# A change to a kernel

A Trainium2 kernel in Tile for eight cores. Each change is traced through the code before it is run; then its result is given, and at the end why.

## The inputs

From the reference program:

~~~python
kernel_name = 'mk_flamingo_gated_d1_seqx_r8_05314f'
~~~

The reference program's inputs, by name, type and shape, before any split over the cores:

~~~text
x: bfloat16 [8, 56, 128]
ctx_1024: bfloat16 [8, 1500, 128]
g_xattn: bfloat16 [1]
g_ffn: bfloat16 [1]
L0_xattn_w_q: bfloat16 [128, 1024]
L0_xattn_w_k: bfloat16 [128, 1024]
L0_xattn_w_v: bfloat16 [128, 1024]
L0_xattn_w_o: bfloat16 [1024, 128]
L0_ffn_router_w: bfloat16 [128, 14]
L0_ffn_rms_w: bfloat16 [14, 128]
L0_ffn_w1: bfloat16 [14, 128, 256]
L0_ffn_w2: bfloat16 [14, 256, 128]
L0_ffn_rms_w_s: bfloat16 [2, 128]
L0_ffn_w1_s: bfloat16 [2, 128, 256]
L0_ffn_w2_s: bfloat16 [2, 256, 128]
~~~

## The kernel

This version passes the check below.

~~~python
import concourse.bass as bass
import concourse.tile as tile
from concourse import mybir
F32 = mybir.dt.float32
BF16 = mybir.dt.bfloat16
ACT = mybir.ActivationFunctionType
ALU = mybir.AluOpType
AX = mybir.AxisListType
ET = mybir.EngineType
T = 56
D = 128
E_R = 14
E_S = 2
EPS_LN = 1e-5
EPS_RMS = 1.1920929e-07
EPS_GATE = 1e-9
def input_shard_spec():
    core = ("core_a", "core_b", "hbm")
    return {"x": (core, None, None), "ctx_1024": (core, None, None)}
def kernel(tc, ins, outs):
    nc = tc.nc
    with nc.allow_low_precision(reason="bf16 operands of matmuls"):
        with tc.sbuf_pool(name="sb", bufs=1) as sb, tc.psum_pool(name="ps", bufs=1) as ps:
            with tc.manual_schedule(engines={ET.PE, ET.Activation, ET.DVE, ET.SP}):
                _body(tc, nc, ins, outs[0], sb, ps)
def _body(tc, nc, ins, out, sb, ps):
    def st(shape, dt, name):
        return sb.tile(shape, dt, name=name)
    V, S, G, PE = nc.vector, nc.scalar, nc.gpsimd, nc.tensor
    x = st([T, D], BF16, "x")
    ctx = st([T, D], BF16, "ctx")
    wq = [st([D, 512], BF16, f"wq{c}") for c in range(2)]
    wk = [st([D, 512], BF16, f"wk{c}") for c in range(2)]
    wv = st([D, 1024], BF16, "wv")
    wo = st([D, 8, D], BF16, "wo")
    w1 = [st([D, 4, 256], BF16, f"w1_{i}") for i in range(4)]
    w2 = [st([D, 4, 256], BF16, f"w2_{i}") for i in range(4)]
    W1, W2 = ins["L0_ffn_w1"], ins["L0_ffn_w2"]
    W1S, W2S = ins["L0_ffn_w1_s"], ins["L0_ffn_w2_s"]
    nc.sync.dma_start(out=x[:], in_=ins["x"][0, :, :])
    nc.sync.dma_start(out=ctx[:], in_=ins["ctx_1024"][0, 0:T, :])
    for c in range(2):
        cs = slice(512 * c, 512 * c + 512)
        nc.sync.dma_start(out=wk[c][:], in_=ins["L0_xattn_w_k"][:, cs])
        nc.sync.dma_start(out=wq[c][:], in_=ins["L0_xattn_w_q"][:, cs])
    nc.sync.dma_start(out=wv[:], in_=ins["L0_xattn_w_v"][:, :])
    nc.sync.dma_start(out=wo[:], in_=ins["L0_xattn_w_o"][:, :].rearrange("(c p) d -> p c d", p=D))
    for i in range(4):
        if i == 0:
            nc.sync.dma_start(out=w1[0][:, 0:2], in_=W1S[:, :, :].rearrange("e d f -> d e f"))
            nc.sync.dma_start(out=w1[0][:, 2:4], in_=W1[0:2, :, :].rearrange("e d f -> d e f"))
        else:
            a = 4 * i - 2
            nc.sync.dma_start(out=w1[i][:], in_=W1[a:a + 4, :, :].rearrange("e d f -> d e f"))
    for i in range(4):
        if i == 0:
            nc.sync.dma_start(out=w2[0][:, 0:2], in_=W2S[:, :, :].rearrange("e (p c) d -> p e (c d)", c=2))
            nc.sync.dma_start(out=w2[0][:, 2:4], in_=W2[0:2, :, :].rearrange("e (p c) d -> p e (c d)", c=2))
        else:
            a = 4 * i - 2
            nc.sync.dma_start(out=w2[i][:], in_=W2[a:a + 4, :, :].rearrange("e (p c) d -> p e (c d)", c=2))
    S.preload_act_table_set("natural_log_exp_and_others")
    identf = st([D, D], F32, "identf")
    G.memset(identf[:], 0.0)
    G.affine_select(out=identf[:], in_=identf[:], compare_op=ALU.not_equal, fill=1.0,
                    base=0, pattern=[[-1, D]], channel_multiplier=1)
    rmsw = st([16, D], BF16, "rmsw")
    rw = st([D, E_R], BF16, "rw")
    gb = st([T, 2], BF16, "gb")
    G.dma_start(out=gb[:, 0:1], in_=ins["g_xattn"][:].unsqueeze(0).to_broadcast([T, 1]))
    G.dma_start(out=gb[:, 1:2], in_=ins["g_ffn"][:].unsqueeze(0).to_broadcast([T, 1]))
    mask = st([T, 2, 64], BF16, "mask")
    G.memset(mask[:], 0.0)
    G.affine_select(out=mask[:], in_=mask[:], compare_op=ALU.is_ge, fill=-100.0,
                    base=0, pattern=[[0, 2], [-1, 64]], channel_multiplier=1)
    G.dma_start(out=rmsw[0:2, :], in_=ins["L0_ffn_rms_w_s"][:, :])
    G.dma_start(out=rmsw[2:16, :], in_=ins["L0_ffn_rms_w"][:, :])
    G.dma_start(out=rw[:], in_=ins["L0_ffn_router_w"][:, :])
    cst = st([T, 4], F32, "cst")
    e12 = EPS_LN * EPS_RMS / (1.0 + EPS_RMS)
    for j, v in enumerate((EPS_LN, e12)):
        V.memset(cst[:, j:j + 1], v)
    eps1, eps12 = cst[:, 0:1], cst[:, 1:2]
    bones = st([D, 2], BF16, "bones")
    V.memset(bones[:], 0.0)
    V.memset(bones[0:64, 0:1], 1.0)
    V.memset(bones[64:128, 1:2], 1.0)
    kz = [st([D, 4, 2, 64], BF16, f"k{c}") for c in range(2)]
    vbd = st([D, 8, 2, 64], BF16, "vbd")
    for c in range(2):
        V.memset(kz[c][:].rearrange("p a b c -> p (a b c)").bitcast(F32), 0.0)
    ident = st([D, D], BF16, "ident")
    V.tensor_copy(ident[:], identf[:])
    i56 = ident[0:T, 0:T]
    i56f = identf[0:T, 0:T]
    i8f = st([T, T], F32, "i8f")
    V.tensor_scalar(i8f[:], i56f, 0.125, None, ALU.mult)
    i100 = st([T, T], BF16, "i100")
    V.tensor_scalar(i100[:], i56f, 100.0, None, ALU.mult)
    V.memset(vbd[:].rearrange("p a b c -> p (a b c)").bitcast(F32), 0.0)
    def stats(src, name):
        s6 = st([T, 6], F32, name + "6")
        mv = st([T, 2], F32, name + "mv")
        V.bn_stats(s6[:], src)
        V.bn_aggr(mv[:], s6[:])
        return mv
    def rsqrt(var, eps, name):
        l = st([T, 1], F32, name + "l")
        r = st([T, 1], F32, name + "r")
        S.activation(l[:], var, ACT.Ln, bias=eps)
        S.activation(r[:], l[:], ACT.Exp, scale=-0.5)
        return r
    def mtile(shape, dt, name, bufs=2):
        return ps.tile(shape, dt, name=name, tag="m", bufs=bufs)
    mv1 = stats(x[:], "s1")
    xc = st([T, D], BF16, "xc")
    V.tensor_scalar(xc[:], x[:], mv1[:, 0:1], None, ALU.subtract)
    r1 = rsqrt(mv1[:, 1:2], eps1, "r1")
    ctp = mtile([D, T], BF16, "ctp")
    PE.transpose(ctp[:], ctx[:], i56)
    ct = st([D, T], BF16, "ct")
    S.copy(ct[:], ctp[:])
    xtp = mtile([D, T], BF16, "xtp")
    PE.transpose(xtp[:], xc[:], i56)
    xt = st([D, T], BF16, "xt")
    V.tensor_copy(xt[:], xtp[:])
    rbp = mtile([D, T], F32, "rbp")
    PE.matmul(rbp[:], r1[:].to_broadcast([T, D]), i8f[:], start=True, stop=True)
    rbs = st([D, T], F32, "rbs")
    V.tensor_copy(rbs[:], rbp[:])
    sA, sT = [], []
    for c in range(2):
        s = ps.tile([T, 8, T], F32, name=f"s{c}", tag="s", bufs=2)
        sA.append(s)
        t = ps.tile([D, 4, T], F32, name=f"st{c}", tag="t", bufs=2)
        sT.append(t)
    def masks(c):
        PE.matmul(sA[c][:], i100[:], mask[:, 0:1, 0:T].to_broadcast([T, 8, T]), start=True, stop=False)
        PE.matmul(sT[c][:], mask[:].rearrange("q a k -> q (a k)"),
                  i100[:, None, :].to_broadcast([T, 4, T]), start=True, stop=False)
    masks(0)
    masks(1)
    q = [st([D, 4, T], BF16, f"q{c}") for c in range(2)]
    def proj(c):
        kp = ps.tile([D, 4, T], F32, name=f"kp{c}", tag="p", bufs=2)
        for p in range(4):
            PE.matmul(kp[:, p, :], wk[c][:, p * D:(p + 1) * D], ct[:], start=True, stop=True)
        S.copy(kz[c][0:64, :, 0, 0:T], kp[0:64])
        if c == 0:
            V.tensor_copy(kz[c][64:128, :, 1, 0:T], kp[64:128])
        else:
            S.copy(kz[c][64:128, :, 1, 0:T], kp[64:128])
        qp = ps.tile([D, 4, T], F32, name=f"qp{c}", tag="p", bufs=2)
        for p in range(4):
            PE.matmul(qp[:, p, :], wq[c][:, p * D:(p + 1) * D], xt[:], start=True, stop=True)
        V.tensor_tensor(q[c][:], qp[:], rbs[:, None, :].to_broadcast([D, 4, T]), ALU.mult)
    def scores(c):
        for p in range(4):
            PE.matmul(sA[c][:, 2 * p:2 * p + 2, :], q[c][:, p, :], kz[c][:, p, :, 0:T],
                      start=False, stop=(p == 3))
    def scores_t(c):
        for p in range(4):
            PE.matmul(sT[c][:, p, :], kz[c][:, p], q[c][:, p, :], start=False, stop=False)
    nm, e, pn = [None] * 2, [None] * 2, [None] * 2
    def negmax(c):
        nm[c] = st([T, 8], BF16, f"nm{c}")
        V.tensor_reduce(nm[c][:], sA[c][:], axis=AX.X, op=ALU.max, negate=True)
    def add_max(c):
        for a in range(2):
            for p in range(4):
                PE.matmul(sT[c][64 * a:64 * a + 64, p, :], nm[c][:, 2 * p + a:2 * p + a + 1].to_broadcast([T, 64]),
                          i56, start=False, stop=(p == 3))
    def expo(c):
        e[c] = st([D, 4, T], BF16, f"e{c}")
        S.activation(e[c][:], sT[c][:], ACT.Exp)
    def norm1(c):
        z = mtile([T, 8], F32, f"z{c}")
        for j in range(4):
            PE.matmul(z[:, 2 * j:2 * j + 2], e[c][:, j, :], bones[:], start=True, stop=True)
        r = st([T, 8], BF16, f"r{c}")
        V.reciprocal(r[:], z[:])
        return r
    def norm2(c, r):
        rb = ps.tile([D, 4, T], F32, name=f"rb{c}", tag="s", bufs=2)
        for a in range(2):
            for p in range(4):
                PE.matmul(rb[64 * a:64 * a + 64, p, :], r[:, 2 * p + a:2 * p + a + 1].to_broadcast([T, 64]), i56,
                          start=True, stop=True)
        pn[c] = st([D, 4, T], BF16, f"pn{c}")
        V.tensor_tensor(pn[c][:], e[c][:], rb[:], ALU.mult)
    proj(0)
    proj(1)
    scores(0)
    negmax(0)
    scores_t(0)
    scores(1)
    negmax(1)
    scores_t(1)
    add_max(0)
    expo(0)
    vp = ps.tile([D, 8, T], F32, name="vp", tag="p", bufs=2)
    for p in range(8):
        PE.matmul(vp[:, p, :], wv[:, p * D:(p + 1) * D], ct[:], start=True, stop=True)
    add_max(1)
    expo(1)
    r_0 = norm1(0)
    norm2(0, r_0)
    tg = st([T, 2], F32, "tg")
    eg = st([T, 2], F32, "eg")
    S.copy(vbd[0:64, :, 0, 0:T], vp[0:64])
    S.copy(vbd[64:128, :, 1, 0:T], vp[64:128])
    S.activation(eg[:], gb[:], ACT.Exp, scale=2.0)
    r_1 = norm1(1)
    norm2(1, r_1)
    V.tensor_scalar(eg[:], eg[:], 1.0, None, ALU.add)
    V.reciprocal(eg[:], eg[:])
    V.tensor_scalar(tg[:], eg[:], -2.0, 1.0, ALU.mult, ALU.add)
    u = st([D, 8, D], BF16, "u")
    for c in range(2):
        up = ps.tile([D, 4, D], F32, name=f"up{c}", tag="p", bufs=2)
        for j in range(4):
            PE.matmul(up[:, j, :], vbd[:, 4 * c + j], wo[:, 4 * c + j, :], start=True, stop=True)
        if c == 0:
            S.copy(u[:, 0:4, :], up[:])
        else:
            V.tensor_copy(u[:, 4:8, :], up[:])
    o = ps.tile([T, D], F32, name="o", tag="s", bufs=2)
    for p in range(8):
        PE.matmul(o[:], pn[p // 4][:, p % 4, :], u[:, p, :], start=(p == 0), stop=(p == 7))
    x2 = st([T, D], F32, "x2")
    V.scalar_tensor_tensor(x2[:], o[:], tg[:, 0:1], x[:], ALU.mult, ALU.add)
    rtp = mtile([D, 16], BF16, "rtp")
    PE.transpose(rtp[:], rmsw[:], ident[0:16, 0:16])
    rt = st([D, 16], BF16, "rt")
    S.copy(rt[:], rtp[:])
    rwx = st([D, 16, T], BF16, "rwx")
    G.tensor_copy(rwx[:], rt[:].unsqueeze(2).to_broadcast([D, 16, T]))
    mv2 = stats(x2[:], "s2")
    xc2 = st([T, D], BF16, "xc2")
    V.tensor_scalar(xc2[:], x2[:], mv2[:, 0:1], None, ALU.subtract)
    rb_ = rsqrt(mv2[:, 1:2], eps12, "r2b")
    htp = mtile([D, T], BF16, "htp")
    PE.transpose(htp[:], xc2[:], i56)
    rbp2 = mtile([D, T], F32, "rbp2")
    PE.matmul(rbp2[:], rb_[:].to_broadcast([T, D]), i56f, start=True, stop=True)
    ra_ = rsqrt(mv2[:, 1:2], eps1, "r2a")
    S.preload_act_table_set("silu_and_others")
    xct = st([D, T], BF16, "xct")
    V.tensor_copy(xct[:], htp[:])
    ht = st([D, T], BF16, "ht")
    V.tensor_tensor(ht[:], xct[:], rbp2[:], ALU.mult)
    ys = st([D, 16, T], BF16, "ys")
    def scale_y(i):
        V.tensor_tensor(ys[:, 4 * i:4 * i + 4, :], ht[:, None, :].to_broadcast([D, 4, T]),
                        rwx[:, 4 * i:4 * i + 4, :], ALU.mult)
    scale_y(0)
    lp = mtile([T, E_R], F32, "lp")
    PE.matmul(lp[:], xct[:], rw[:], start=True, stop=True)
    m8 = st([T, 8], F32, "m8")
    V.max(m8[:], lp[:])
    scale_y(1)
    mid = st([T, 1], F32, "mid")
    V.tensor_scalar(mid[:], m8[:, 0:1], m8[:, 1:2], -0.5, ALU.add, ALU.mult)
    bm = st([T, 1], F32, "bm")
    V.tensor_scalar(bm[:], mid[:], ra_[:], None, ALU.mult)
    sel = st([T, E_R], F32, "sel")
    V.tensor_scalar(sel[:], lp[:], m8[:, 1:2], None, ALU.is_ge)
    dl = st([T, E_R], F32, "dl")
    V.tensor_scalar(dl[:], lp[:], m8[:, 0:1], ra_[:], ALU.subtract, ALU.mult)
    scale_y(2)
    scale_y(3)
    uu = st([T, E_R], F32, "uu")
    S.activation(uu[:], lp[:], ACT.Tanh, bias=bm[:], scale=ra_[:])
    th = st([T, E_R], F32, "th")
    S.activation(th[:], dl[:], ACT.Tanh, scale=0.5)
    me = st([T, E_R], BF16, "me")
    V.scalar_tensor_tensor(me[:], uu[:], 1.0, sel[:], ALU.add, ALU.mult)
    hs = []
    def ffn1(i):
        hp = ps.tile([D, 4, 2, T], F32, name=f"hp{i}", tag="p" if i < 2 else "t", bufs=2)
        for j in range(4):
            for c in range(2):
                PE.matmul(hp[:, j, c, :], w1[i][:, j, c::2], ys[:, 4 * i + j, :], start=True, stop=True)
        s = st([D, 4, 2, T], BF16, f"hs{i}")
        S.activation(s[:], hp[:], ACT.Silu)
        hs.append(s)
    gbc = [ps.tile([D, 8, T], F32, name=f"g{k}", tag="s", bufs=2) for k in range(2)]
    def gates(k):
        for ex_ in range(2, 16):
            if ex_ // 8 == k:
                PE.matmul(gbc[k][:, ex_ % 8, :], me[:, ex_ - 2:ex_ - 1].to_broadcast([T, D]), i56,
                          start=True, stop=True)
    ffn1(0)
    ffn1(1)
    gates(0)
    ffn1(2)
    gates(1)
    ffn1(3)
    op2 = ps.tile([T, 2, D], F32, name="op2", tag="m", bufs=2)
    for ex_ in range(2):
        for c in range(2):
            PE.matmul(op2[:, 0, :], hs[0][:, ex_, c, :], w2[0][:, ex_, c * D:(c + 1) * D],
                      start=(ex_ + c == 0), stop=(ex_ + c == 2))
    dn = st([T, E_R], F32, "dn")
    V.tensor_scalar(dn[:], th[:], -1.0, 1.0, ALU.mult, ALU.add)
    hg = []
    def gate(i):
        lo = 2 if i == 0 else 0
        g = st([D, 4, 2, T], BF16, f"hg{i}")
        gsrc = gbc[i // 2][:, 4 * (i % 2) + lo:4 * (i % 2) + 4, :]
        V.tensor_tensor(g[:, lo:], hs[i][:, lo:],
                        gsrc.unsqueeze(2).to_broadcast([D, 4 - lo, 2, T]), ALU.mult)
        hg.append(g)
    gate(0)
    V.reciprocal(dn[:], dn[:])
    gate(1)
    ex = st([T, E_R], F32, "ex")
    zz = st([T, 2], F32, "zz")
    V.scalar_tensor_tensor(ex[:], th[:], 1.0, dn[:], ALU.add, ALU.mult, accum_out=zz[:, 0:1])
    gate(2)
    junk = st([T, E_R], F32, "junk")
    V.scalar_tensor_tensor(junk[:], ex[:], 1.0, sel[:], ALU.mult, ALU.mult, accum_out=zz[:, 1:2])
    xs = st([T, D], F32, "xs")
    V.scalar_tensor_tensor(xs[:], op2[:, 0, :], tg[:, 1:2], x2[:], ALU.mult, ALU.add)
    gate(3)
    rd = st([T, 1], F32, "rd")
    V.tensor_scalar(rd[:], zz[:, 0:1], EPS_GATE, zz[:, 1:2], ALU.mult, ALU.add)
    V.reciprocal(rd[:], rd[:])
    rn = st([T, 1], F32, "rn")
    V.tensor_scalar(rn[:], zz[:, 1:2], tg[:, 1:2], 0.5, ALU.mult, ALU.mult)
    V.tensor_scalar(rd[:], rd[:], rn[:], None, ALU.mult)
    for ex_ in range(2, 16):
        for c in range(2):
            PE.matmul(op2[:, 1, :], hg[ex_ // 4][:, ex_ % 4, c, :], w2[ex_ // 4][:, ex_ % 4, c * D:(c + 1) * D],
                      start=(ex_ == 2 and c == 0), stop=(ex_ == 15 and c == 1))
    mine = st([T, D], BF16, "mine")
    V.scalar_tensor_tensor(mine[:], op2[:, 1, :], rd[:], xs[:], ALU.mult, ALU.add)
    every = st([T, 8, D], BF16, "every")
    with tc.collective(replica_groups=[list(range(8))], shared_outs=[every[:]], sems=1) as cc:
        (recv,) = cc.sems
        inc = cc.remote_dma_broadcast_einops(every[:], mine[:], remote_sem=recv, repeat="R p f -> S p R f")
        cc.wait_inc(recv, inc, acquire=[every[:]])
    nc.sync.dma_start(out=out[:, :, :].rearrange("r p f -> p r f"), in_=every[:])
~~~

## The check

Each version is built for the chip and then run in the instruction-level simulator with its race detector on. The run must end, and the outputs must be finite and agree with the reference within bounds. A version can fail by a data race, a semaphore race, a deadlock, NaN or inf, wrong values, a read of memory that it has not written, or a refusal by the build. The simulator fills memory that was never written with NaN and refuses most reads of bytes that still belong to an earlier tile. Tile gives a tile its slot at its first write; tiles of one tag take their slots in the order in which the code first writes them, while other ready work may be reordered; a deadlock over slots is found when the kernel is built. The race detector takes semaphore waits and drains, with what follows from them, as order. Queue order serves between TensorE's matmuls and transposes, except in the row-tile case below; on another engine it does not order a compute instruction's write after an earlier compute instruction's read, whatever the distance. It also counts as data races, when nothing orders them, two engines on one PSUM bank and 32-partition quadrant, reads included; two matmuls from different row tiles of one tiling mode into one bank and quadrant; and two Pool instructions in which different Q7 cores both read or both write the same 16 partitions, the cores being counted from each operand's start partition. A wait on an engine's compute instruction covers its earlier compute instructions. Most reads of SBUF or PSUM bytes last written under another tensor's name are refused, padding included.

## Change 1, to the kernel above

~~~diff
--- before.py
+++ after.py
@@ -61,23 +61,24 @@
             nc.sync.dma_start(out=w2[i][:], in_=W2[a:a + 4, :, :].rearrange("e (p c) d -> p e (c d)", c=2))
     S.preload_act_table_set("natural_log_exp_and_others")
     identf = st([D, D], F32, "identf")
-    G.memset(identf[:], 0.0)
-    G.affine_select(out=identf[:], in_=identf[:], compare_op=ALU.not_equal, fill=1.0,
-                    base=0, pattern=[[-1, D]], channel_multiplier=1)
+    mask = st([D, 2, 64], BF16, "mask")
     rmsw = st([16, D], BF16, "rmsw")
     rw = st([D, E_R], BF16, "rw")
     gb = st([T, 2], BF16, "gb")
-    G.dma_start(out=gb[:, 0:1], in_=ins["g_xattn"][:].unsqueeze(0).to_broadcast([T, 1]))
-    G.dma_start(out=gb[:, 1:2], in_=ins["g_ffn"][:].unsqueeze(0).to_broadcast([T, 1]))
-    mask = st([T, 2, 64], BF16, "mask")
-    G.memset(mask[:], 0.0)
-    G.affine_select(out=mask[:], in_=mask[:], compare_op=ALU.is_ge, fill=-100.0,
-                    base=0, pattern=[[0, 2], [-1, 64]], channel_multiplier=1)
-    G.dma_start(out=rmsw[0:2, :], in_=ins["L0_ffn_rms_w_s"][:, :])
-    G.dma_start(out=rmsw[2:16, :], in_=ins["L0_ffn_rms_w"][:, :])
-    G.dma_start(out=rw[:], in_=ins["L0_ffn_router_w"][:, :])
+    with tc.manual_schedule(engines={ET.Pool}):
+        G.memset(identf[:], 0.0)
+        G.affine_select(out=identf[:], in_=identf[:], compare_op=ALU.not_equal, fill=1.0,
+                        base=0, pattern=[[-1, D]], channel_multiplier=1)
+        G.affine_select(out=mask[:], in_=mask[:], compare_op=ALU.is_ge, fill=-100.0,
+                        base=0, pattern=[[0, 2], [-1, 64]], channel_multiplier=1)
+        G.dma_start(out=gb[:, 0:1], in_=ins["g_xattn"][:].unsqueeze(0).to_broadcast([T, 1]))
+        G.dma_start(out=gb[:, 1:2], in_=ins["g_ffn"][:].unsqueeze(0).to_broadcast([T, 1]))
+        G.dma_start(out=rmsw[0:2, :], in_=ins["L0_ffn_rms_w_s"][:, :])
+        G.dma_start(out=rmsw[2:16, :], in_=ins["L0_ffn_rms_w"][:, :])
+        G.dma_start(out=rw[:], in_=ins["L0_ffn_router_w"][:, :])
     cst = st([T, 4], F32, "cst")
     e12 = EPS_LN * EPS_RMS / (1.0 + EPS_RMS)
+    V.memset(mask[:].rearrange("p a b -> p (a b)").bitcast(F32), 0.0)
     for j, v in enumerate((EPS_LN, e12)):
         V.memset(cst[:, j:j + 1], v)
     eps1, eps12 = cst[:, 0:1], cst[:, 1:2]
@@ -87,69 +88,63 @@
     V.memset(bones[64:128, 1:2], 1.0)
     kz = [st([D, 4, 2, 64], BF16, f"k{c}") for c in range(2)]
     vbd = st([D, 8, 2, 64], BF16, "vbd")
+    i100 = st([D, T], BF16, "i100")
+    ident = st([D, D], BF16, "ident")
     for c in range(2):
         V.memset(kz[c][:].rearrange("p a b c -> p (a b c)").bitcast(F32), 0.0)
-    ident = st([D, D], BF16, "ident")
+    V.memset(vbd[:].rearrange("p a b c -> p (a b c)").bitcast(F32), 0.0)
+    i56f = identf[0:T, 0:T]
+    i56 = ident[0:T, 0:T]
+    i8f = st([T, T], F32, "i8f")
+    V.tensor_scalar(i100[:], identf[:, 0:T], 100.0, None, ALU.mult)
     V.tensor_copy(ident[:], identf[:])
-    i56 = ident[0:T, 0:T]
-    i56f = identf[0:T, 0:T]
-    i8f = st([T, T], F32, "i8f")
     V.tensor_scalar(i8f[:], i56f, 0.125, None, ALU.mult)
-    i100 = st([T, T], BF16, "i100")
-    V.tensor_scalar(i100[:], i56f, 100.0, None, ALU.mult)
-    V.memset(vbd[:].rearrange("p a b c -> p (a b c)").bitcast(F32), 0.0)
     def stats(src, name):
         s6 = st([T, 6], F32, name + "6")
         mv = st([T, 2], F32, name + "mv")
         V.bn_stats(s6[:], src)
         V.bn_aggr(mv[:], s6[:])
         return mv
-    def rsqrt(var, eps, name):
+    def rsqrt(var, eps, name, dt=F32):
         l = st([T, 1], F32, name + "l")
-        r = st([T, 1], F32, name + "r")
+        r = st([T, 1], dt, name + "r")
         S.activation(l[:], var, ACT.Ln, bias=eps)
         S.activation(r[:], l[:], ACT.Exp, scale=-0.5)
         return r
     def mtile(shape, dt, name, bufs=2):
         return ps.tile(shape, dt, name=name, tag="m", bufs=bufs)
+    sA = [ps.tile([T, 8, T], F32, name=f"s{c}", tag="s", bufs=2) for c in range(2)]
+    sT = [ps.tile([D, 4, T], F32, name=f"st{c}", tag="t", bufs=2) for c in range(2)]
+    def mask_s(c):
+        PE.matmul(sA[c][:], i100[:], mask[:, 0:1, 0:T].to_broadcast([D, 8, T]), start=True, stop=False)
+    def mask_t(c):
+        PE.matmul(sT[c][:], mask[:].rearrange("q a k -> q (a k)"),
+                  i100[:, None, :].to_broadcast([D, 4, T]), start=True, stop=False)
     mv1 = stats(x[:], "s1")
     xc = st([T, D], BF16, "xc")
     V.tensor_scalar(xc[:], x[:], mv1[:, 0:1], None, ALU.subtract)
-    r1 = rsqrt(mv1[:, 1:2], eps1, "r1")
+    mask_s(0)
+    mask_t(0)
     ctp = mtile([D, T], BF16, "ctp")
     PE.transpose(ctp[:], ctx[:], i56)
     ct = st([D, T], BF16, "ct")
     S.copy(ct[:], ctp[:])
+    mask_s(1)
     xtp = mtile([D, T], BF16, "xtp")
     PE.transpose(xtp[:], xc[:], i56)
     xt = st([D, T], BF16, "xt")
     V.tensor_copy(xt[:], xtp[:])
-    rbp = mtile([D, T], F32, "rbp")
-    PE.matmul(rbp[:], r1[:].to_broadcast([T, D]), i8f[:], start=True, stop=True)
+    r1 = rsqrt(mv1[:, 1:2], eps1, "r1")
+    mask_t(1)
     rbs = st([D, T], F32, "rbs")
-    V.tensor_copy(rbs[:], rbp[:])
-    sA, sT = [], []
-    for c in range(2):
-        s = ps.tile([T, 8, T], F32, name=f"s{c}", tag="s", bufs=2)
-        sA.append(s)
-        t = ps.tile([D, 4, T], F32, name=f"st{c}", tag="t", bufs=2)
-        sT.append(t)
-    def masks(c):
-        PE.matmul(sA[c][:], i100[:], mask[:, 0:1, 0:T].to_broadcast([T, 8, T]), start=True, stop=False)
-        PE.matmul(sT[c][:], mask[:].rearrange("q a k -> q (a k)"),
-                  i100[:, None, :].to_broadcast([T, 4, T]), start=True, stop=False)
-    masks(0)
-    masks(1)
     q = [st([D, 4, T], BF16, f"q{c}") for c in range(2)]
-    def proj(c):
+    def proj_k(c):
         kp = ps.tile([D, 4, T], F32, name=f"kp{c}", tag="p", bufs=2)
         for p in range(4):
             PE.matmul(kp[:, p, :], wk[c][:, p * D:(p + 1) * D], ct[:], start=True, stop=True)
         S.copy(kz[c][0:64, :, 0, 0:T], kp[0:64])
-        if c == 0:
-            V.tensor_copy(kz[c][64:128, :, 1, 0:T], kp[64:128])
-        else:
-            S.copy(kz[c][64:128, :, 1, 0:T], kp[64:128])
+        S.copy(kz[c][64:128, :, 1, 0:T], kp[64:128])
+    def proj_q(c):
         qp = ps.tile([D, 4, T], F32, name=f"qp{c}", tag="p", bufs=2)
         for p in range(4):
             PE.matmul(qp[:, p, :], wq[c][:, p * D:(p + 1) * D], xt[:], start=True, stop=True)
@@ -188,61 +183,65 @@
                           start=True, stop=True)
         pn[c] = st([D, 4, T], BF16, f"pn{c}")
         V.tensor_tensor(pn[c][:], e[c][:], rb[:], ALU.mult)
-    proj(0)
-    proj(1)
+    proj_k(0)
+    rbp = mtile([D, T], F32, "rbp")
+    PE.matmul(rbp[:], r1[:].to_broadcast([T, D]), i8f[:], start=True, stop=True)
+    V.tensor_copy(rbs[:], rbp[:])
+    proj_q(0)
+    proj_k(1)
+    proj_q(1)
     scores(0)
     negmax(0)
     scores_t(0)
     scores(1)
     negmax(1)
     scores_t(1)
-    add_max(0)
-    expo(0)
     vp = ps.tile([D, 8, T], F32, name="vp", tag="p", bufs=2)
     for p in range(8):
         PE.matmul(vp[:, p, :], wv[:, p * D:(p + 1) * D], ct[:], start=True, stop=True)
+    S.copy(vbd[0:64, :, 0, 0:T], vp[0:64])
+    add_max(0)
+    expo(0)
+    S.copy(vbd[64:128, :, 1, 0:T], vp[64:128])
     add_max(1)
     expo(1)
-    r_0 = norm1(0)
-    norm2(0, r_0)
+    rr0 = norm1(0)
+    u = st([D, 8, D], BF16, "u")
+    def make_u(c):
+        up = ps.tile([D, 4, D], F32, name=f"up{c}", tag="p", bufs=2)
+        for j in range(4):
+            PE.matmul(up[:, j, :], vbd[:, 4 * c + j], wo[:, 4 * c + j, :], start=True, stop=True)
+        S.copy(u[:, 4 * c:4 * c + 4, :], up[:])
+    make_u(0)
+    norm2(0, rr0)
+    rr1 = norm1(1)
+    make_u(1)
+    norm2(1, rr1)
     tg = st([T, 2], F32, "tg")
     eg = st([T, 2], F32, "eg")
-    S.copy(vbd[0:64, :, 0, 0:T], vp[0:64])
-    S.copy(vbd[64:128, :, 1, 0:T], vp[64:128])
     S.activation(eg[:], gb[:], ACT.Exp, scale=2.0)
-    r_1 = norm1(1)
-    norm2(1, r_1)
     V.tensor_scalar(eg[:], eg[:], 1.0, None, ALU.add)
     V.reciprocal(eg[:], eg[:])
     V.tensor_scalar(tg[:], eg[:], -2.0, 1.0, ALU.mult, ALU.add)
-    u = st([D, 8, D], BF16, "u")
-    for c in range(2):
-        up = ps.tile([D, 4, D], F32, name=f"up{c}", tag="p", bufs=2)
-        for j in range(4):
-            PE.matmul(up[:, j, :], vbd[:, 4 * c + j], wo[:, 4 * c + j, :], start=True, stop=True)
-        if c == 0:
-            S.copy(u[:, 0:4, :], up[:])
-        else:
-            V.tensor_copy(u[:, 4:8, :], up[:])
-    o = ps.tile([T, D], F32, name="o", tag="s", bufs=2)
-    for p in range(8):
-        PE.matmul(o[:], pn[p // 4][:, p % 4, :], u[:, p, :], start=(p == 0), stop=(p == 7))
-    x2 = st([T, D], F32, "x2")
-    V.scalar_tensor_tensor(x2[:], o[:], tg[:, 0:1], x[:], ALU.mult, ALU.add)
     rtp = mtile([D, 16], BF16, "rtp")
     PE.transpose(rtp[:], rmsw[:], ident[0:16, 0:16])
     rt = st([D, 16], BF16, "rt")
     S.copy(rt[:], rtp[:])
     rwx = st([D, 16, T], BF16, "rwx")
     G.tensor_copy(rwx[:], rt[:].unsqueeze(2).to_broadcast([D, 16, T]))
+    o = ps.tile([T, D], F32, name="o", tag="s", bufs=2)
+    for p in range(8):
+        PE.matmul(o[:], pn[p // 4][:, p % 4, :], u[:, p, :], start=(p == 0), stop=(p == 7))
+    x2 = st([T, D], F32, "x2")
+    V.scalar_tensor_tensor(x2[:], o[:], tg[:, 0:1], x[:], ALU.mult, ALU.add)
     mv2 = stats(x2[:], "s2")
     xc2 = st([T, D], BF16, "xc2")
     V.tensor_scalar(xc2[:], x2[:], mv2[:, 0:1], None, ALU.subtract)
-    rb_ = rsqrt(mv2[:, 1:2], eps12, "r2b")
+    rb_ = rsqrt(mv2[:, 1:2], eps12, "r2b", BF16)
     htp = mtile([D, T], BF16, "htp")
     PE.transpose(htp[:], xc2[:], i56)
     rbp2 = mtile([D, T], F32, "rbp2")
-    PE.matmul(rbp2[:], rb_[:].to_broadcast([T, D]), i56f, start=True, stop=True)
+    PE.matmul(rbp2[:], rb_[:].to_broadcast([T, D]), i56, start=True, stop=True)
     ra_ = rsqrt(mv2[:, 1:2], eps1, "r2a")
     S.preload_act_table_set("silu_and_others")
     xct = st([D, T], BF16, "xct")
@@ -253,57 +252,58 @@
     def scale_y(i):
         V.tensor_tensor(ys[:, 4 * i:4 * i + 4, :], ht[:, None, :].to_broadcast([D, 4, T]),
                         rwx[:, 4 * i:4 * i + 4, :], ALU.mult)
-    scale_y(0)
     lp = mtile([T, E_R], F32, "lp")
     PE.matmul(lp[:], xct[:], rw[:], start=True, stop=True)
+    lg = st([T, E_R], F32, "lg")
     m8 = st([T, 8], F32, "m8")
-    V.max(m8[:], lp[:])
+    mid = st([T, 1], F32, "mid")
+    dl = st([T, E_R], F32, "dl")
+    sel = st([T, E_R], F32, "sel")
+    uu = st([T, E_R], F32, "uu")
+    th = st([T, E_R], F32, "th")
+    me = st([T, E_R], BF16, "me")
+    scale_y(0)
+    V.tensor_scalar(lg[:], lp[:], ra_[:], None, ALU.mult)
     scale_y(1)
-    mid = st([T, 1], F32, "mid")
+    V.max(m8[:], lg[:])
+    scale_y(2)
     V.tensor_scalar(mid[:], m8[:, 0:1], m8[:, 1:2], -0.5, ALU.add, ALU.mult)
-    bm = st([T, 1], F32, "bm")
-    V.tensor_scalar(bm[:], mid[:], ra_[:], None, ALU.mult)
-    sel = st([T, E_R], F32, "sel")
-    V.tensor_scalar(sel[:], lp[:], m8[:, 1:2], None, ALU.is_ge)
-    dl = st([T, E_R], F32, "dl")
-    V.tensor_scalar(dl[:], lp[:], m8[:, 0:1], ra_[:], ALU.subtract, ALU.mult)
-    scale_y(2)
+    V.tensor_scalar(sel[:], lg[:], m8[:, 1:2], None, ALU.is_ge)
     scale_y(3)
-    uu = st([T, E_R], F32, "uu")
-    S.activation(uu[:], lp[:], ACT.Tanh, bias=bm[:], scale=ra_[:])
-    th = st([T, E_R], F32, "th")
-    S.activation(th[:], dl[:], ACT.Tanh, scale=0.5)
-    me = st([T, E_R], BF16, "me")
+    V.tensor_scalar(dl[:], lg[:], m8[:, 0:1], 0.5, ALU.subtract, ALU.mult)
+    S.activation(uu[:], lg[:], ACT.Tanh, bias=mid[:])
     V.scalar_tensor_tensor(me[:], uu[:], 1.0, sel[:], ALU.add, ALU.mult)
-    hs = []
-    def ffn1(i):
+    hps, hs, hg = [], [], []
+    for i in range(4):
         hp = ps.tile([D, 4, 2, T], F32, name=f"hp{i}", tag="p" if i < 2 else "t", bufs=2)
         for j in range(4):
             for c in range(2):
                 PE.matmul(hp[:, j, c, :], w1[i][:, j, c::2], ys[:, 4 * i + j, :], start=True, stop=True)
-        s = st([D, 4, 2, T], BF16, f"hs{i}")
-        S.activation(s[:], hp[:], ACT.Silu)
-        hs.append(s)
+        hps.append(hp)
     gbc = [ps.tile([D, 8, T], F32, name=f"g{k}", tag="s", bufs=2) for k in range(2)]
-    def gates(k):
+    for k in range(2):
         for ex_ in range(2, 16):
             if ex_ // 8 == k:
                 PE.matmul(gbc[k][:, ex_ % 8, :], me[:, ex_ - 2:ex_ - 1].to_broadcast([T, D]), i56,
                           start=True, stop=True)
-    ffn1(0)
-    ffn1(1)
-    gates(0)
-    ffn1(2)
-    gates(1)
-    ffn1(3)
-    op2 = ps.tile([T, 2, D], F32, name="op2", tag="m", bufs=2)
+    for i in range(4):
+        s = st([D, 4, 2, T], BF16, f"hs{i}")
+        S.activation(s[:], hps[i][:], ACT.Silu)
+        hs.append(s)
+        if i == 0:
+            S.activation(th[:], dl[:], ACT.Tanh)
+    osh = mtile([T, D], F32, "osh")
     for ex_ in range(2):
         for c in range(2):
-            PE.matmul(op2[:, 0, :], hs[0][:, ex_, c, :], w2[0][:, ex_, c * D:(c + 1) * D],
+            PE.matmul(osh[:], hs[0][:, ex_, c, :], w2[0][:, ex_, c * D:(c + 1) * D],
                       start=(ex_ + c == 0), stop=(ex_ + c == 2))
     dn = st([T, E_R], F32, "dn")
-    V.tensor_scalar(dn[:], th[:], -1.0, 1.0, ALU.mult, ALU.add)
-    hg = []
+    ex = st([T, E_R], F32, "ex")
+    junk = st([T, E_R], F32, "junk")
+    zz = st([T, 2], F32, "zz")
+    xs = st([T, D], F32, "xs")
+    rd = st([T, 1], F32, "rd")
+    rn = st([T, 1], F32, "rn")
     def gate(i):
         lo = 2 if i == 0 else 0
         g = st([D, 4, 2, T], BF16, f"hg{i}")
@@ -312,29 +312,25 @@
                         gsrc.unsqueeze(2).to_broadcast([D, 4 - lo, 2, T]), ALU.mult)
         hg.append(g)
     gate(0)
+    V.tensor_scalar(dn[:], th[:], -1.0, 1.0, ALU.mult, ALU.add)
+    gate(1)
     V.reciprocal(dn[:], dn[:])
-    gate(1)
-    ex = st([T, E_R], F32, "ex")
-    zz = st([T, 2], F32, "zz")
+    gate(2)
     V.scalar_tensor_tensor(ex[:], th[:], 1.0, dn[:], ALU.add, ALU.mult, accum_out=zz[:, 0:1])
-    gate(2)
-    junk = st([T, E_R], F32, "junk")
+    gate(3)
     V.scalar_tensor_tensor(junk[:], ex[:], 1.0, sel[:], ALU.mult, ALU.mult, accum_out=zz[:, 1:2])
-    xs = st([T, D], F32, "xs")
-    V.scalar_tensor_tensor(xs[:], op2[:, 0, :], tg[:, 1:2], x2[:], ALU.mult, ALU.add)
-    gate(3)
-    rd = st([T, 1], F32, "rd")
+    V.scalar_tensor_tensor(xs[:], osh[:], tg[:, 1:2], x2[:], ALU.mult, ALU.add)
     V.tensor_scalar(rd[:], zz[:, 0:1], EPS_GATE, zz[:, 1:2], ALU.mult, ALU.add)
+    V.tensor_scalar(rn[:], zz[:, 1:2], tg[:, 1:2], 0.5, ALU.mult, ALU.mult)
     V.reciprocal(rd[:], rd[:])
-    rn = st([T, 1], F32, "rn")
-    V.tensor_scalar(rn[:], zz[:, 1:2], tg[:, 1:2], 0.5, ALU.mult, ALU.mult)
     V.tensor_scalar(rd[:], rd[:], rn[:], None, ALU.mult)
+    oro = mtile([T, D], F32, "oro")
     for ex_ in range(2, 16):
         for c in range(2):
-            PE.matmul(op2[:, 1, :], hg[ex_ // 4][:, ex_ % 4, c, :], w2[ex_ // 4][:, ex_ % 4, c * D:(c + 1) * D],
+            PE.matmul(oro[:], hg[ex_ // 4][:, ex_ % 4, c, :], w2[ex_ // 4][:, ex_ % 4, c * D:(c + 1) * D],
                       start=(ex_ == 2 and c == 0), stop=(ex_ == 15 and c == 1))
     mine = st([T, D], BF16, "mine")
-    V.scalar_tensor_tensor(mine[:], op2[:, 1, :], rd[:], xs[:], ALU.mult, ALU.add)
+    V.scalar_tensor_tensor(mine[:], oro[:], rd[:], xs[:], ALU.mult, ALU.add)
     every = st([T, 8, D], BF16, "every")
     with tc.collective(replica_groups=[list(range(8))], shared_outs=[every[:]], sems=1) as cc:
         (recv,) = cc.sems
~~~

### Trace

1. The hunks, in order:
   - Setup: `mask` grows from `[T, 2, 64]` to `[D, 2, 64]`. The GpSimd setup moves into a nested `tc.manual_schedule(engines={ET.Pool})`. `G.memset(mask[:], 0.0)` goes, and `V.memset(mask[:]...bitcast(F32), 0.0)` appears after the block.
   - Constants: `i100` becomes `[D, T]`, and `vbd` is cleared earlier.
   - `rsqrt` gains a dtype. `mask_s`/`mask_t` replace `masks`, and r1, rbp and the transposes move.
   - `proj` splits into `proj_k`/`proj_q`, and all k copies go to ScalarE.
   - Middle: vp and its copies move, `make_u` interleaves with `norm1`/`norm2`, and the rtp/rwx part precedes `o`. `rb_` is BF16 against `i56`.
   - Router: `lg` is the scaled `lp`; max, sel, dl and uu use `lg`.
   - FFN: matmuls first, then gates, then Silus. `op2` becomes two "m" tiles, `osh` and `oro`, and the tail operations are interleaved.

2. Writers and readers of `mask`, in the order the code writes them. First access: `G.affine_select(out=mask[:], in_=mask[:], compare_op=ALU.is_ge, fill=-100.0, ...)`. Second access: `V.memset(mask[:].rearrange("p a b -> p (a b)").bitcast(F32), 0.0)`, after `cst = st(...)`. Then come the TensorE reads in `mask_s(0)`, `mask_t(0)`, `mask_s(1)` and `mask_t(1)`. In the old code `G.memset(mask[:], 0.0)` stood before the select; that line is deleted.

3. Question: does anything else write `mask` before the select reads it? The Pool block contains one memset, `G.memset(identf[:], 0.0)`, which writes `identf` only. The next select is `identf` onto itself. The DMAs write `gb`, `rmsw` and `rw`. `st(...)` only names the tile; it writes nothing. The pool has `bufs=1` and each name has its own tag, so no earlier contents exist under the name `mask`. The select's input is therefore 128 partitions x 128 BF16 elements (256 bytes per partition) with no writer.

4. Question: could the DVE memset be placed ahead of the select, since it is on another engine and waits for nothing else? Dependencies follow the traced order. The select is traced first and reads and writes `mask`; the memset, traced second, overwrites the same bytes, so it is a later write to be ordered after them. Tile's reordering covers ready work, and the memset is not ready until the select has finished. Nothing printed orders memset before select. The suspicion holds: the select reads unwritten bytes.

5. What the select does with them: with base 0, `channel_multiplier=1` and pattern `[[0, 2], [-1, 64]]`, the tested value is p - k.
   - At p=0, only k=0 is kept from the input; k=1..63 become -100.
   - At p=55, k=0..55 are kept.
   - At p=127, all 64 are kept in both halves.

   The kept elements come from unwritten memory, which the simulator holds as NaN. The read itself is what the check refuses.

6. Had the read been tolerated, the memset would then zero all of `mask`, including the -100 entries. `mask_s` and `mask_t` would multiply `i100` by zeros, so the causal -10000 bias would vanish and later keys would enter the softmax. That is a second consequence of the same misplaced line, met later, and would be finite wrong values.

7. The other changed shapes in that area: viewing `[128, 2, 64]` BF16 as F32 gives 64 words, legal for a DVE write into SBUF. `i100` takes `identf[:, 0:T]`, written on all 128 partitions; rows 56..127 are zero, so K=128 contractions add nothing beyond T. `mask_t` has 128 stationary columns and 4*56=224 outputs. `mask_s` has 448 outputs, within 512. These close.

8. PSUM tags. Sum of banks: m 2, s 2, t 2, p 2, eight in all.
   - "p" order of first writes: kp0, qp0, kp1, qp1, vp, up0, up1, hp0, hp1. up0 takes qp0's successor slot after qp1's multiply, up1 after both vp copies, and those copies precede the u copies on ScalarE.
   - "s": s0, s1, rb0, rb1, o, g0, g1. rb0 follows `negmax(0)`; g0 follows the rb1 multiply and g1 follows x2.
   - "t": st0, st1, hp2, hp3, freed by the exponentials.
   - "m": ctp, xtp, rbp, z0, z1, rtp, htp, rbp2, lp, osh, oro; every predecessor's reader is earlier on its engine.

   No cycle appears.

9. Moved reads in the middle. `make_u(0)` reads `vbd`, whose padding is zeroed by `V.memset(vbd...)` early and whose two halves are copied by ScalarE before it. `norm2(0, rr0)` uses r of `norm1(0)`. `q` uses `rbs`, written before `proj_q(0)`. `tg` is written before x2. All have earlier writers.

10. FFN order: all 32 first-layer matmuls, then the gate matmuls wait for `me`, which needs only `uu` and `sel`. The Silus are later on ScalarE than the `uu` Tanh, so no wait runs backwards. hp0..hp3 occupy four slots at once, two of "p" and two of "t". `hps[i]` is read after all of its writes. `th` is written between Silu 0 and 1, before `dn`. Closed.

11. Arithmetic: `lg` is `lp` times a positive `ra_`, so the order of the logits stays. `dl` is half the scaled difference, matching the old Tanh with scale 0.5, and `mid` as bias equals the old `bm`. `rb_` in BF16 loses a rounding of at most about 2^-8, comparable to that of BF16 `ht`. `osh` and `oro` as separate tiles keep each accumulation in its own bank. Nothing here fails.

12. Weighing: the select on `mask` reads 128 partitions never written, on every schedule that respects the traced order, near the start of the kernel and before any score is formed. The lost causal mask is later and follows from the same displacement; NaN on the way is another face of the same read. The forecast is a refused read of unwritten memory.

Verdict before the run: it reads memory that it has not written, or goes out of bounds (chance of passing: 4 in 100).

### Result

The version read memory that it had not written, or went out of bounds.

~~~text
concourse.bass_interp.WorkerFailure: Worker process crashed during simulation: 1 (exit code 1), 2 (exit code 1), 3 (exit code 1), 4 (exit code 1), 6 (exit code 1), 7 (exit code 1), 8 (exit code 1)
Worker 1 raised RuntimeError: Attempt to read data for sbuf tensor mask_138 (id: 23) accessed memory that's uninitialized
(The other workers' errors are in this exception's `raised`, and on stderr.)
~~~

## Trying a fix

Steps 2 to 4 found this fault. The message's `mask_138` (id: 23), named by Worker 1, is the tile `mask`, which the select reads before its only clearing, by `V.memset`. A repair has to supply zeros first, kept on VectorE, right after the tile is named.

~~~diff
--- before.py
+++ after.py
@@ -63,4 +63,5 @@
     identf = st([D, D], F32, "identf")
     mask = st([D, 2, 64], BF16, "mask")
+    V.memset(mask[:].rearrange("p a b -> p (a b)").bitcast(F32), 0.0)
     rmsw = st([16, D], BF16, "rmsw")
     rw = st([D, E_R], BF16, "rw")
@@ -79,5 +80,4 @@
     cst = st([T, 4], F32, "cst")
     e12 = EPS_LN * EPS_RMS / (1.0 + EPS_RMS)
-    V.memset(mask[:].rearrange("p a b -> p (a b)").bitcast(F32), 0.0)
     for j, v in enumerate((EPS_LN, e12)):
         V.memset(cst[:, j:j + 1], v)
~~~

The memset now covers all 128 partitions and 256 bytes of `mask` before the select, which waits for it across engines; the -100 entries are no longer cleared afterwards. It waits for nothing, so no cycle arises, and no space is added. What remains is a fault the early stop hid, in the moved PSUM tiles or the BF16 `rb_`; the bank count and the order of readers speak against one. Chance of passing: 91 in 100.

The patched version passed the check.

The run confirms that clearing `mask` before the select is enough, and that no fault hid behind the early stop; the patched version was not run on a chip. The patch cures the fault and keeps the clear on the Vector engine, so no part of the change is given up. A Pool memset of `mask` inside the block, before the select, would also serve, but would take back the move to VectorE. The two hunks were run only together.

## Why change 1 failed

Tile tracks dependencies in the order in which the code issues accesses, so a memset written after the select is ordered after it and cannot feed it. Before the change, `G.memset(mask[:], 0.0)` stood ahead of the select and protected it. The rule that a read of unwritten memory is refused comes from the check.

On a chip the result would be wrong too (not run). By the code alone, the late memset clears whatever the select wrote, so all -100 entries vanish. The product with 100 in `i100`, a bias of -10000, is then 0. Later keys enter the softmax, and so do the padded keys 56 to 63, which `bones` sums.

The trace in hindsight. The forecast was right. Steps 2 to 4 decided it, and they hold. The counts recompute: 256 bytes per partition, 448 and 224 mask outputs, 32 first-layer matmuls, eight PSUM banks. Step 6's second consequence, the erased -100 entries, is real in the code though no run reached it; the patched version does not have it, since its memset precedes the select. The passing run bears out steps 7 to 11 for the simulator only.

To carry over. When an initialising write is moved, to another engine or on the same one, check that it still stands in the code before the first operation that reads the buffer, in place or not; Tile orders accesses as they are issued and will not pull a later write forward.
